# A change to a kernel

A Trainium2 kernel in raw Bass. Each change is traced through the code before it is run; then its result is given, and at the end why.

## The inputs

From the reference program:

~~~python
kernel_name = 'mk_prb_d1_jaxref_r4_2dd148'
~~~

The reference program's inputs, by name, type and shape:

~~~text
L0_attn_x: float32 [4, 1024, 256]
L0_attn_Wq: float32 [256, 256]
L0_attn_bq: float32 [256]
L0_attn_Wk: float32 [256, 256]
L0_attn_bk: float32 [256]
L0_attn_Wv: float32 [256, 256]
L0_attn_bv: float32 [256]
L0_attn_Wo: float32 [256, 256]
L0_attn_bo: float32 [256]
L0_ffn_router_w: float32 [16, 256]
L0_ffn_router_b: float32 [16]
L0_ffn_w1: float32 [1024, 256]
L0_ffn_b1: float32 [1024]
L0_ffn_w2: float32 [256, 1024]
L0_ffn_b2: float32 [256]
~~~

## The kernel

This version passes the check below. Parts that the changes do not touch are left out, as marked.

~~~python
from contextlib import ExitStack
import numpy as np
import concourse.bass as bass
from concourse import mybir
F32 = mybir.dt.float32
BF16 = mybir.dt.bfloat16
I32 = mybir.dt.int32
ALU = mybir.AluOpType
ACT = mybir.ActivationFunctionType
AX = mybir.AxisListType
P = 128
B, T, D = 4, 1024, 256
H, HD = 16, 16
F, NBLK, TOPK = 1024, 16, 4
NT = T // P
KB = D // P
FB = F // P
GH = 4
NG = H // GH
HALF = 512
QT = T // NG
VW = 2 * HD
# ... lines 23 to 25 left out
SROWS = KROWS + NPIECE
Q_PIECE = (0, 1, 2, 0, 1, 0)
K_PIECE = (0, 0, 0, 1, 1, 2)
BIG = 1e30
LOWEST = -3e38
EPS = 1e-5
# ... lines 32 to 38 stand in the diff
PROJ = [("proj", r, c) for r in range(4) for c in range(2)]
X_TURNS = [("xnT", u) for u in range(NT // 2)]
NEXT_ROW = {0: X_TURNS[0:2], 1: X_TURNS[2:4], 2: PROJ[0:1], 3: PROJ[1:2], 4: PROJ[2:3], 5: PROJ[3:4],
            7: PROJ[4:5], 8: PROJ[5:6], 9: PROJ[6:7], 10: PROJ[7:8]}
# ... lines 43 to 69 stand in the diff
DVE_FIRST, DVE_STEPS = 7, 31
# ... lines 71 to 81 stand in the diff
class Ring:
    def __init__(self, order, slots):
        self.order, self.slots, self.n = order, slots, 0
    def take(self, *what):
        assert self.order[self.n] == what, (self.order[self.n], what)
        self.n += 1
        return (self.n - 1) % self.slots, self.n - 1
    def end(self):
        assert self.n == len(self.order)
def block_kernel(nc, x, wqT, bq, wkT, bk, wvT, bv, woT, bo, rwT, rb, w1T, b1, w2T, b2,
                 cos_c, sin_c, ident_c, identb_c, tri_c, sel_c, piece_scratch, max_scratch, out):
    with ExitStack() as ctx:
        def sb(name, shape, dt=F32):
            return ctx.enter_context(nc.sbuf_tensor(name, shape, dt))
        def sem(name):
            return ctx.enter_context(nc.semaphore(name))
        s_bank = ctx.enter_context(nc.psum_tensor("s_bank", [P, S_SLOTS, HALF], F32))
        m_bank = ctx.enter_context(nc.psum_tensor("m_bank", [P, M_SLOTS, HALF], F32))
        o_bank = ctx.enter_context(nc.psum_tensor("o_bank", [P, 2, HALF], F32))
        x_sb = sb("x_sb", [P, NT, D])
        xnT = sb("xnT", [P, KB, T])
        yT = sb("yT", [P, KB, T])
        acc = sb("acc", [P, NT, D])
# ... lines 105 to 130 left out
        oT = sb("oT", [P, T])
        y_sb = sb("y_sb", [P, NT, D])
        unsel = sb("unsel", [P, NT, NBLK], BF16)
        unselT = sb("unselT", [P, T], BF16)
        logits = sb("logits", [P, NT, NBLK + TOPK])
# ... lines 136 to 145 left out
        mv = sb("mv", [P, NT, 2])
        rstd = sb("rstd", [P, NT])
        var = sb("var", [P, NT])
        guess = sb("guess", [P, NT], I32)
        square = sb("square", [P, NT])
        x_in = sem("x_in")
        acc_in = sem("acc_in")
        ident_in = sem("ident_in")
        bqk_in = sem("bqk_in")
        bias_in = sem("bias_in")
        wqk_in, wv_in, w1_in, w2_in, wo_in = (sem(n) for n in ("wqk_in", "wv_in", "w1_in", "w2_in", "wo_in"))
        mask_in = sem("mask_in")
        rope_in = sem("rope_in")
        ones_set = sem("ones_set")
        pad_set = sem("pad_set")
        ln_step = sem("ln_step")
        xn_ready = sem("xn_ready")
        acc_ready = sem("acc_ready")
        s_fill = sem("s_fill")
# ... lines 165 to 170 stand in the diff
        roped = sem("roped")
        high_done = sem("high_done")
        rest_done = sem("rest_done")
        mid_done = sem("mid_done")
        low_done = sem("low_done")
        pieces_out = [sem("pieces_out0"), sem("pieces_out1")]
        stacked = [sem("stacked0"), sem("stacked1")]
        unsel_ready = sem("unsel_ready")
        max_pcs = sem("max_pcs")
        max_out = sem("max_out")
        max_left = sem("max_left")
        max_rows = sem("max_rows")
        pv_done = sem("pv_done")
        o_out = sem("o_out")
        stored = sem("stored")
        x_rows = x.rearrange("(b t p) d -> b p t d", p=P, t=NT)
        out_rows = out.rearrange("(b t p) d -> b p t d", p=P, t=NT)
        scratch_out = max_scratch.rearrange("k (r n) -> (k r) n", n=P)
        def quarter(g):
            return slice(g * QT, (g + 1) * QT)
        def rope_pair(r):
            return rope_sb[:, r % 2, 0, :], rope_sb[:, r % 2, 1, :]
        block = ctx.enter_context(nc.Block())
        @block.sync
# ... lines 195 to 201 stand in the diff
            sp.dma_start(bqk_sb[:, 0, :], bq).then_inc(bqk_in, 16)
            sp.dma_start(bqk_sb[:, 1, :], bk).then_inc(bqk_in, 16)
            sp.dma_start(cos_sb[:], cos_c).then_inc(rope_in, 16)
            sp.dma_start(sin_sb[:], sin_c).then_inc(rope_in, 16)
            sp.dma_start(wv_sb[:, :, 0:D], wvT.rearrange("(k p) n -> p k n", p=P)).then_inc(wv_in, 16)
            sp.dma_start(wv_sb[:, :, D:D + NBLK], rwT.rearrange("(k p) n -> p k n", p=P)).then_inc(wv_in, 16)
# ... lines 208 to 218 left out
            def store_pieces(row, r):
                sp.wait_ge(low_done, row * 4 + r + 1)
                if r == 0:
                    for stack in stacked:
                        sp.nop(nofuse=True)
                        sp.wait_ge(stack, row * 2 * STACK_INC + BASE)
                sp.dma_start(piece_scratch[r], pieces[:, r % 2, :, :]).then_inc(pieces_out[r // 2], 16)
            def load_stacks(row, g, groups_done):
                mb = g // 2
                sp.wait_ge(pieces_out[mb], row * 32 + 32 + BASE)
                sp.nop(nofuse=True)
                if groups_done is not None:
                    sp.wait_ge(pv_done, groups_done * NU + BASE)
                for qk, stack, order in ((0, q_st, Q_PIECE), (1, k_st, K_PIECE)):
                    heads = piece_scratch[2 * mb + qk, (g % 2) * GH * HD:(g % 2 + 1) * GH * HD]
                    heads = heads.rearrange("(c d) k n -> k d c n", d=HD)
                    for t in range(NTERM):
                        sp.dma_start(stack[t * HD:(t + 1) * HD, g % 2, :, :],
                                     heads[order[t]]).then_inc(stacked[g % 2], 16)
            for r in range(2):
                store_pieces(0, r)
# ... lines 240 to 270 stand in the diff
                pool.wait_ge(turned, row * 4 + r + 1)
                if r == 0:
                    pool.wait_ge(rope_in, 32)
                _, y2 = rope_pair(r)
                nc.gpsimd.tensor_tensor(y2, y2, sin_sb[:], ALU.mult).then_inc(sin_done, 1)
            def low_piece(row, r):
                pool.wait_ge(mid_done, row * 4 + r + 1)
# ... lines 278 to 280 left out
            def rope_all(row):
                rope_sin(row, 0)
                rope_sin(row, 1)
                low_piece(row, 0)
                low_piece(row, 1)
                rope_sin(row, 2)
                rope_sin(row, 3)
                low_piece(row, 2)
                low_piece(row, 3)
            def place_maxima(b, g):
                pool.wait_ge(m_out, m_count(b, ("maxT", g)))
                pool.nop(nofuse=True)
                pool.dma_start(scratch_out, max_pcT[:]).then_inc(max_out, 16)
                pool.wait_ge(max_out, (b * NG + g + 1) * 16)
                pool.sem_inc(max_left, 1)
                pool.wait_ge(pv_done, (b * NG + max(g - 1, 0)) * NU + BASE)
# ... lines 297 to 299 left out
            pool.sem_inc(max_left, BASE)
            nc.gpsimd.memset(unselT[:], 0.0).then_inc(ones_set, 1)
            nc.gpsimd.memset(v_sb[:, :, :, HD:VW], 1.0).then_inc(ones_set, 1)
            pool.wait_ge(ones_set, 2)
            nc.gpsimd.memset(k_st[KROWS:P, :, :, :], 1.0).then_inc(ones_set, 1)
            pool.wait_ge(ones_set, 3)
            rope_all(0)
# ... lines 307 to 320 stand in the diff
            act.sem_inc(o_out, BASE)
            def bank_of(ring, count, *what):
                slot, n = ring.take(*what)
                act.wait_ge(s_fill, count + n + 1)
                return s_bank[:, slot, :]
            def high_piece(row, r):
                y, _ = rope_pair(r)
                act.wait_ge(roped, row * 4 + r + 1)
                if r == 2:
                    act.wait_ge(pieces_out[0], row * 32 + 32 + BASE)
                elif r == 0:
                    act.wait_ge(pieces_out[1], row * 32 + BASE)
                nc.scalar.activation(pieces[:, r % 2, 0, :], y, ACT.Copy).then_inc(high_done, 1)
            def mid_piece(row, r):
                _, y2 = rope_pair(r)
                act.wait_ge(rest_done, row * 4 + r + 1)
                nc.scalar.activation(pieces[:, r % 2, 1, :], y2, ACT.Copy).then_inc(mid_done, 1)
            def take_v(t, bank):
                nc.scalar.activation(v_sb[:, t, :, 0:HD], bank[:, 0:D].rearrange("p (h d) -> p h d", h=H),
                                     ACT.Copy).then_inc(s_out, 1)
            first = Ring(S_FIRST, S_SLOTS)
            for r in range(2):
                high_piece(0, r)
                mid_piece(0, r)
                act.wait_ge(ones_set, 2)
                for t in range(r * NT // 2, (r + 1) * NT // 2):
                    take_v(t, bank_of(first, 0, "v", t))
            for r in range(2, 4):
# ... lines 349 to 360 stand in the diff
                        for i in range(2):
                            m = 2 * u + i
                            last = nc.scalar.activation(hT[:, m, :], bank[:, i * QT:(i + 1) * QT], ACT.Relu,
                                                        bias=b1_sb[:, m:m + 1])
                        last.then_inc(s_out, 1)
                def take_o(g, c):
                    act.wait_ge(pv_done, b * NG * NU + g * NU + (4 if c == 0 else NU) + BASE)
                    nc.scalar.activation(oT[:, c * HALF:(c + 1) * HALF], o_bank[:, c, :],
                                         ACT.Copy).then_inc(o_out, 1)
                def exps(g, k):
                    c, j = UNITS[k]
                    w = (c + 1) * HALF - max(c * HALF, j * P)
                    act.wait_ge(pv_done, b * NG * NU + max(g * NU + k - P_SLOTS + 1, 0) + BASE)
                    for h in range(GH):
                        nc.scalar.activation(probs[:, k % P_SLOTS, h, 0:w], filled("score", g, k, h)[:, 0:w], ACT.Exp,
                                             scale=SCALE).then_inc(s_out, 1)
                act.wait_ge(bias_in, 16 * 5)
                hidden(0)
                hidden(1)
                for g in range(NG):
                    if g in (1, 3):
# ... lines 382 to 406 stand in the diff
            pe.sem_inc(pv_done, BASE)
            def s_bank_free(ring, count, *what):
                slot, n = ring.take(*what)
                pe.wait_ge(s_out, count + max(n - S_SLOTS + 1, 0) + BASE)
                return s_bank[:, slot, :]
            def turn_x(u, bank):
                for k in range(KB):
                    for i in range(2):
                        at = (2 * k + i) * P
                        last = nc.tensor.transpose(bank[:, at:at + P], x_sb[:, 2 * u + i, k * P:(k + 1) * P], ident[:])
                last.then_inc(m_fill, 1)
            def project(r, c, k, bank):
                mb, w = r // 2, (wq_sb, wk_sb)[r % 2]
                last = nc.tensor.matmul(bank, w[:, k, mb * P:(mb + 1) * P],
                                        xnT[:, k, c * HALF:(c + 1) * HALF], start=(k == 0), stop=(k == KB - 1))
                if k == KB - 1:
                    last.then_inc(m_fill, 1)
            def route(bank):
                for t in range(NT):
                    for k in range(KB):
                        last = nc.tensor.matmul(bank[:, t * NBLK:(t + 1) * NBLK], xnT[:, k, t * P:(t + 1) * P],
                                                wv_sb[:, k, D:D + NBLK], start=(k == 0), stop=(k == KB - 1))
                last.then_inc(m_fill, 1)
            def values(t, bank):
                for k in range(KB):
                    last = nc.tensor.matmul(bank[:, 0:D], xnT[:, k, t * P:(t + 1) * P], wv_sb[:, k, 0:D],
                                            start=(k == 0), stop=(k == KB - 1))
                last.then_inc(s_fill, 1)
            def turn_unselected(row, bank):
                pe.wait_ge(unsel_ready, row + 1)
                for t in range(NT):
                    last = nc.tensor.transpose(bank.bitcast(BF16)[0:NBLK, t * P:(t + 1) * P], unsel[:, t, :], identb[:])
                last.then_inc(m_fill, 1)
            def m_bank_free(ring, count, *what):
                slot, n = ring.take(*what)
                pe.wait_ge(m_out, count + max(n - M_SLOTS + 1, 0) + BASE)
# ... lines 443 to 449 left out
            pe.wait_ge(m_out, NT // 2 + BASE)
            for r in range(4):
# ... lines 452 to 455 left out
                if r == 1:
                    pe.wait_ge(wv_in, 32)
                    route(m_bank_free(mfirst, 0, "logits"))
                    for t in range(NT):
                        values(t, s_bank_free(sfirst, 0, "v", t))
            pe.wait_ge(mask_in, 48)
            turn_unselected(0, m_bank_free(mfirst, 0, "unselT"))
            pe.wait_ge(w1_in, 16)
            pe.wait_ge(w2_in, 16)
            pe.wait_ge(ones_set, 3)
# ... lines 466 to 478 stand in the diff
                        o = bank[:, i * QT:(i + 1) * QT]
# ... lines 480 to 499 stand in the diff
                    for n in range(first, end):
                        h, (i, c, w) = n % GH, MAXU[n // GH]
                        bank = m_free("max", g, n)
                        nc.tensor.matmul(bank[:, 0:w], q_st[0:KROWS, g % 2, h, i * P:(i + 1) * P],
                                         k_st[0:KROWS, g % 2, h, c * HALF:c * HALF + w],
                                         start=True, stop=True).then_inc(m_fill, 1)
                def turn_maxima(g, bank):
                    pe.wait_ge(max_pcs, b * NG + g + 1)
                    nc.tensor.transpose(bank.bitcast(BF16)[0:NPIECE * GH * NT, 0:P],
                                        max_pc[:].rearrange("p k r -> p (k r)"), identb[:]).then_inc(m_fill, 1)
                def turn_o(g, c):
                    pe.wait_ge(o_out, b * 2 * NG + 2 * g + c + 1 + BASE)
                    bank = m_free("oT", g, c)
                    for t in range(4):
                        last = nc.tensor.transpose(bank[:, t * P:(t + 1) * P],
                                                   oT[:, c * HALF + t * P:c * HALF + (t + 1) * P], ident[:])
                    last.then_inc(m_fill, 1)
                def scores(g, k, h):
                    c, j = UNITS[k]
                    q0 = max(c * HALF, j * P)
                    w = (c + 1) * HALF - q0
                    bank = s_free("score", g, k, h)
                    last = nc.tensor.matmul(bank[:, 0:w], k_st[0:SROWS, g % 2, h, j * P:(j + 1) * P],
                                            q_st[0:SROWS, g % 2, h, q0:q0 + w], start=True, stop=not diagonal(c, j))
                    if diagonal(c, j):
                        last = nc.tensor.matmul(bank[:, 0:P], tri_k, identb[:], start=False, stop=True)
                    last.then_inc(s_fill, 1)
                def pv(g, k):
# ... lines 528 to 533 stand in the diff
                        last = nc.tensor.matmul(o_bank[h * VW:(h + 1) * VW, c, q0:HALF], v_sb[:, j, g * GH + h, :],
# ... lines 535 to 565 stand in the diff
                                max_units(g + 1, k * GH + h, k * GH + h + 1)
                            if next_row and next_row[0][0][0] == "xnT":
                                what = next_row.pop(0)[0]
                                if h % 2 == 0:
                                    pe.wait_ge(xn_ready, (b + 1) * NT + 2 * what[1] + 2)
                                    turn_x(what[1], m_free(*what))
                            elif next_row and h % 2 == 1:
                                what, s = next_row.pop(0)
                                if what == ("proj", 0, 0) and s == 0:
                                    pe.wait_ge(m_out, m_count(b, ("xnT", NT // 2 - 1)))
# ... lines 576 to 584 stand in the diff
                        pv(g, k)
                ffn_tile(3, 0, m_free("ffn", 3, 0))
# ... lines 587 to 595 stand in the diff
                    bank = s_free("yT", u)
                    for t in range(4):
# ... lines 598 to 605 stand in the diff
                    for i in range(2):
                        t = 2 * u + i
                        for k in range(KB):
# ... lines 609 to 617 stand in the diff
            def plain():
# ... lines 619 to 625 stand in the diff
                dve.wait_ge(ln_step, done)
                plain()
                def next_step(ins):
                    nonlocal done
                    ins.then_inc(ln_step, 1)
                    done = done + 1
                    dve.wait_ge(ln_step, done)
                for t in range(NT):
                    nc.vector.bn_aggr(mv[:, t, :], stats[:, t, :]).then_inc(ln_step, 1)
                done = done + NT
                dve.wait_ge(ln_step, done)
# ... lines 637 to 646 left out
            def ln_apply():
                for t in range(NT):
                    nc.vector.tensor_scalar(x_sb[:, t, :], x_sb[:, t, :], mv[:, t, 0:1], rstd[:, t:t + 1],
                                            ALU.subtract, ALU.mult).then_inc(xn_ready, 1)
# ... lines 651 to 654 left out
            def take_xnT(u, bank):
                t = slice(2 * u * P, 2 * (u + 1) * P)
                nc.vector.tensor_copy(xnT[:, :, t], bank.rearrange("p (k n) -> p k n", k=KB)).then_inc(m_out, 1)
            def take_projection(r, c, bank, low_count):
                mb, qk = r // 2, r % 2
# ... lines 660 to 669 left out
            def route(bank, count, link):
# ... lines 671 to 675 left out
                for t in range(NT):
                    last = nc.vector.max(top8[:, t, :], logits[:, t, 0:NBLK])
# ... lines 678 to 680 left out
                for t in range(NT):
                    last = nc.vector.match_replace(marked[:, t, :], top4[:, t, :], logits[:, t, :], -LOWEST)
# ... lines 683 to 685 left out
            def take_unselected(bank):
                nc.vector.tensor_copy(unselT[0:NBLK, :], bank.bitcast(BF16)[0:NBLK, :]).then_inc(m_out, 1)
            def rope_sum(row, r, link):
                y, y2 = rope_pair(r)
                if r == 0:
                    dve.wait_ge(rope_in, 32)
                dve.wait_ge(turned, row * 4 + r + 1)
                link(nc.vector.tensor_tensor(y, y, cos_sb[:], ALU.mult))
                dve.wait_ge(sin_done, row * 4 + r + 1)
                nc.vector.tensor_tensor(y, y, y2, ALU.add).then_inc(roped, 1)
            def rest(row, r):
                y, y2 = rope_pair(r)
                dve.wait_ge(high_done, row * 4 + r + 1)
                nc.vector.tensor_tensor(y2, y, pieces[:, r % 2, 0, :], ALU.subtract).then_inc(rest_done, 1)
# ... lines 700 to 706 left out
            first = Ring(M_FIRST, M_SLOTS)
# ... lines 708 to 730 left out
            route(bank, first.n + BASE, first_link)
# ... lines 732 to 734 left out
            for r in range(2, 4):
                rope_sum(0, r, first_link)
                rest(0, r)
            bank = first_filled("unselT")
            dve.wait_ge(ones_set, 1)
# ... lines 740 to 747 stand in the diff
                def link(ins):
                    steps[0] += 1
                    ins.then_inc(dve_step, 1)
                    dve.wait_ge(dve_step, b * DVE_STEPS + DVE_FIRST + steps[0])
                def max_units(g, first, end):
                    for n in range(first, end):
                        h, (i, c, w) = n % GH, MAXU[n // GH]
                        bank = filled("max", g, n)
                        to = part_max[:, g % 2, h, i, c:c + 1]
                        if c * HALF + w == (i + 1) * P:
                            plain()
                            ins = nc.vector.tensor_tensor_reduce(bank[:, 0:w], bank[:, 0:w], tri[:, HALF - w:HALF],
                                                                 1.0, LOWEST, ALU.add, ALU.max, to)
                        else:
                            ins = nc.vector.tensor_reduce(to, bank[:, 0:w], AX.X, ALU.max)
                        ins.then_inc(m_out, 1)
                def split_maxima(g):
                    dve.wait_ge(m_out, m_count(b, ("max", g, NMAX - 1)))
                    link(nc.vector.tensor_reduce(row_max[:], part_max[:, g % 2].rearrange("p h i c -> p (h i) c"),
                                                 AX.X, ALU.max))
                    link(nc.vector.tensor_scalar(max_pc[:, 0, :], row_max[:], -1.0, None, ALU.mult))
                    link(nc.vector.scalar_tensor_tensor(max_rest[:], row_max[:], -1.0, max_pc[:, 0, :],
                                                        ALU.mult, ALU.subtract))
                    link(nc.vector.tensor_copy(max_pc[:, 1, :], max_rest[:]))
                    nc.vector.tensor_tensor(max_pc[:, 2, :], max_rest[:], max_pc[:, 1, :],
                                            ALU.subtract).then_inc(max_pcs, 1)
                def copy_maxima(g):
                    bank = filled("maxT", g)
# ... lines 776 to 785 stand in the diff
                    o = y_sb[:, 4 * c:4 * c + 4, g * GH * HD:(g + 1) * GH * HD].rearrange("p t (h d) -> p t h d", h=GH)
                    nc.vector.tensor_tensor(o, bank[:, :, :, 0:HD],
                                            recip[:, c, :, :, None].broadcast_to([P, 4, GH, HD]),
                                            ALU.mult).then_inc(m_out, 1)
                def next_half(r, c):
# ... lines 791 to 800 stand in the diff
                    copy_maxima(g)
# ... lines 802 to 853 stand in the diff
    angle = (np.arange(1, T + 1, dtype=np.float32)[:, None] * theta[None, :]).astype(np.float64)
    lane = np.arange(P) % (HD // 2)
    sign = np.where(np.arange(P) % HD < HD // 2, -1.0, 1.0)
    cos = np.cos(angle).T[lane].astype(np.float32)
    sin = (np.sin(angle).T[lane] * sign[:, None]).astype(np.float32)
    tri = np.zeros((P, HALF), np.float32)
    tri[:, HALF - P:] = np.where(np.arange(P)[None, :] > np.arange(P)[:, None], -BIG, 0.0)
    sel = np.zeros((P, FB, P), np.float32)
# ... lines 862 to 890 left out
~~~

## The check

Each version is built for the chip and then run in the instruction-level simulator with its race detector on. The run must end, and the outputs must be finite and agree with the reference within bounds. A version can fail by a data race, a semaphore race, a deadlock, NaN or inf, wrong values, a read of memory that it has not written, or a refusal by the build. The simulator fills memory that was never written with NaN and refuses most reads of bytes that still belong to an earlier tile.

## Change 1, to the kernel above

~~~diff
--- before.py
+++ after.py
@@ -32,7 +32,8 @@
 SCALE = 1.0 / float(HD) ** 0.5
 UNITS = [(c, j) for c in range(2) for j in range(NT) if j * P < (c + 1) * HALF]
 NU = len(UNITS)
-MAXU = [(i, c, min(HALF, (i + 1) * P - c * HALF)) for i in range(NT) for c in range(2) if c * HALF < (i + 1) * P]
+ALL_MAXU = [(i, c, min(HALF, (i + 1) * P - c * HALF)) for i in range(NT) for c in range(2) if c * HALF < (i + 1) * P]
+MAXU = [ALL_MAXU[n] for n in (2, 1, 3, 7, 4, 6, 8, 10, 11, 9, 0, 5)]
 NMAX = GH * len(MAXU)
 S_SLOTS, M_SLOTS, P_SLOTS = 3, 3, 3
 LAG = 2
@@ -43,27 +44,26 @@
 S_FIRST = [("v", t) for t in range(NT)]
 M_FIRST = X_TURNS + PROJ[0:4] + [("logits",)] + PROJ[4:8] + [("unselT",)]
 S_ORDER = [("hidden", q, u) for q in range(2) for u in range(FB // 2)]
-M_ORDER = [("max", 0, n) for n in range(16)]
-for _i in range(2):
-    M_ORDER += [("ffn", 0, _i)] + [("max", 0, n) for n in range(16 + 8 * _i, 24 + 8 * _i)]
-M_ORDER += [("max", 0, n) for n in range(32, NMAX)]
+M_ORDER = [("max", 0, n) for n in range(NMAX)]
 for _g in range(NG):
     M_ORDER += [("maxT", _g)]
     if _g in (0, 2):
         M_ORDER += [("ffn", 1 + _g // 2, i) for i in range(2)]
     else:
         S_ORDER += [("hidden", 2 + _g // 2, u) for u in range(FB // 2)]
+    if _g:
+        M_ORDER += [("oT", _g - 1, c) for c in range(2)]
     for _k in range(NU):
         S_ORDER += [("score", _g, _k, h) for h in range(GH)]
         if _g + 1 < NG:
             M_ORDER += [("max", _g + 1, n) for n in range(_k * GH, (_k + 1) * GH)]
         else:
             M_ORDER += NEXT_ROW.get(_k, [])
-        if _k == 3 and _g:
-            M_ORDER += [("oT", _g - 1, c) for c in range(2)]
 S_ORDER += [("v", t) for t in range(4)] + [("yT", u) for u in range(4)] + [("v", t) for t in range(4, NT)]
 M_ORDER += [("ffn", 3, 0), ("oT", 3, 0), ("oT", 3, 1), ("ffn", 3, 1), ("logits",)]
 M_ORDER += [("out", u) for u in range(NT // 2)] + [("unselT",)]
+S_LAST = [what for what in S_ORDER if what[0] != "v"]
+M_LAST = [what for what in M_ORDER if what[0] not in ("xnT", "proj", "logits", "unselT")]
 N_S, N_M = len(S_ORDER), len(M_ORDER)
 STACK_INC = 16 * 2 * NTERM
 BASE = 1
@@ -71,11 +71,17 @@
 RSQRT_MAGIC = float(0x5F3759DF)
 NEWTON = 4
 LN_STEPS = 2 * NT + 3 + 3 * NEWTON
+def is_last(b):
+    return isinstance(b, int) and b == B - 1
+def s_order(b):
+    return S_LAST if is_last(b) else S_ORDER
+def m_order(b):
+    return M_LAST if is_last(b) else M_ORDER
 def s_count(b, what=None):
-    n = S_ORDER.index(what) + 1 if what else 0
+    n = s_order(b).index(what) + 1 if what else 0
     return b * N_S + len(S_FIRST) + n + BASE
 def m_count(b, what=None):
-    n = M_ORDER.index(what) + 1 if what else 0
+    n = m_order(b).index(what) + 1 if what else 0
     return b * N_M + len(M_FIRST) + n + BASE
 def diagonal(c, j):
     return j * P >= c * HALF
@@ -165,6 +171,8 @@
         s_out = sem("s_out")
         m_fill = sem("m_fill")
         m_out = sem("m_out")
+        quarter_fill = sem("quarter_fill")
+        quarter_out = sem("quarter_out")
         dve_step = sem("dve_step")
         turned = sem("turned")
         sin_done = sem("sin_done")
@@ -195,7 +203,9 @@
         def _(sp):
             for count in (stored, *pieces_out, *stacked):
                 sp.sem_inc(count, BASE)
-            sp.dma_start(x_sb[:], x_rows[0]).then_inc(x_in, 16)
+            for h in range(2):
+                t = slice(h * NT // 2, (h + 1) * NT // 2)
+                sp.dma_start(x_sb[:, t, :], x_rows[0][:, t, :]).then_inc(x_in, 16)
             sp.dma_start(ident[:], ident_c).then_inc(ident_in, 16)
             sp.dma_start(wq_sb[:], wqT.rearrange("(k p) n -> p k n", p=P)).then_inc(wqk_in, 16)
             sp.dma_start(wk_sb[:], wkT.rearrange("(k p) n -> p k n", p=P)).then_inc(wqk_in, 16)
@@ -240,31 +250,36 @@
             load_stacks(0, 0, None)
             for r in range(2, 4):
                 store_pieces(0, r)
-            with sp.Fori(0, B) as b:
+            def batch_row(b):
                 sp.wait_ge(stored, b * 32 + BASE)
                 sp.nop(nofuse=True)
                 sp.dma_start(acc[:], x_rows[b]).then_inc(acc_in, 16)
                 load_stacks(b, 1, b * NG)
-                sp.wait_ge(m_out, m_count(b))
-                sp.nop(nofuse=True)
-                sp.dma_start(x_sb[:], x_rows[(b + 1) % B]).then_inc(x_in, 16)
+                if not is_last(b):
+                    sp.wait_ge(m_out, m_count(b))
+                    sp.nop(nofuse=True)
+                    sp.dma_start(x_sb[:], x_rows[b + 1]).then_inc(x_in, 16)
                 load_stacks(b, 2, b * NG + 1)
                 load_stacks(b, 3, b * NG + 2)
-                for r in range(2):
-                    store_pieces(b + 1, r)
-                load_stacks(b + 1, 0, b * NG + 3)
-                for r in range(2, 4):
-                    store_pieces(b + 1, r)
+                if not is_last(b):
+                    for r in range(2):
+                        store_pieces(b + 1, r)
+                    load_stacks(b + 1, 0, b * NG + 3)
+                    for r in range(2, 4):
+                        store_pieces(b + 1, r)
                 for h in range(2):
                     sp.wait_ge(m_out, m_count(b, ("out", 2 * h + 1)))
                     sp.nop(nofuse=True)
                     t = slice(h * NT // 2, (h + 1) * NT // 2)
                     sp.dma_start(out_rows[b, :, t, :], acc[:, t, :]).then_inc(stored, 16)
+            with sp.Fori(0, B - 1) as b:
+                batch_row(b)
+            batch_row(B - 1)
             sp.wait_ge(stored, B * 32 + BASE)
             sp.wait_ge(x_in, 16 * (B + 1))
-            for mb in range(2):
-                sp.wait_ge(pieces_out[mb], 32 * (B + 1) + BASE)
-            sp.wait_ge(stacked[0], (2 * B + 1) * STACK_INC + BASE)
+            for half in range(2):
+                sp.wait_ge(pieces_out[half], B * 32 + BASE)
+                sp.wait_ge(stacked[half], 2 * B * STACK_INC + BASE)
         @block.gpsimd
         def _(pool):
             def rope_sin(row, r):
@@ -307,14 +322,18 @@
             pool.wait_ge(low_done, 4)
             pool.wait_ge(bias_in, 16 * 5)
             nc.gpsimd.tensor_tensor(bo_sb[:], bo_sb[:], b2_sb[:], ALU.add).then_inc(ones_set, 1)
-            with pool.Fori(0, B) as b:
+            def batch_row(b):
                 pool.wait_ge(ones_set, 4)
                 pool.wait_ge(acc_in, b * 16 + 16)
                 nc.gpsimd.tensor_tensor(acc[:], acc[:], bo_sb[:, None, :].broadcast_to([P, NT, D]),
                                         ALU.add).then_inc(acc_ready, 1)
                 for g in range(NG):
                     place_maxima(b, g)
-                rope_all(b + 1)
+                if not is_last(b):
+                    rope_all(b + 1)
+            with pool.Fori(0, B - 1) as b:
+                batch_row(b)
+            batch_row(B - 1)
         @block.scalar
         def _(act):
             act.sem_inc(s_out, BASE)
@@ -349,12 +368,14 @@
                 high_piece(0, r)
                 mid_piece(0, r)
             first.end()
-            with act.Fori(0, B) as b:
-                ring = Ring(S_ORDER, S_SLOTS)
+            def batch_row(b):
+                ring = Ring(s_order(b), S_SLOTS)
                 def filled(*what):
                     return bank_of(ring, b * N_S + len(S_FIRST), *what)
                 def hidden(q):
-                    if q:
+                    if q == 1:
+                        act.wait_ge(quarter_fill, b * 2 + 2)
+                    elif q:
                         act.wait_ge(m_fill, m_count(b, ("ffn", q - 1, 1)))
                     for u in range(FB // 2):
                         bank = filled("hidden", q, u)
@@ -382,25 +403,30 @@
                         hidden(2 + g // 2)
                     for k in range(NU):
                         exps(g, k)
-                        if g == NG - 1 and k in (5, 7, 10):
+                        if g == NG - 1 and k in (5, 7, 10) and not is_last(b):
                             high_piece(b + 1, (5, 7, 10).index(k))
-                        if g == NG - 1 and k in (6, 8, 11):
+                        if g == NG - 1 and k in (6, 8, 11) and not is_last(b):
                             mid_piece(b + 1, (6, 8, 11).index(k))
                         if k == 6:
                             take_o(g, 0)
                     take_o(g, 1)
-                act.wait_ge(pv_done, (b + 1) * NG * NU + BASE)
-                for t in range(4):
-                    take_v(t, filled("v", t))
-                high_piece(b + 1, 3)
+                if not is_last(b):
+                    act.wait_ge(pv_done, (b + 1) * NG * NU + BASE)
+                    for t in range(4):
+                        take_v(t, filled("v", t))
+                    high_piece(b + 1, 3)
                 for u in range(4):
                     kb, h = u // 2, u % 2
                     nc.scalar.activation(yT[:, kb, h * HALF:(h + 1) * HALF], filled("yT", u), ACT.Identity,
                                          bias=bv_sb[:, kb:kb + 1]).then_inc(s_out, 1)
-                for t in range(4, NT):
-                    take_v(t, filled("v", t))
-                mid_piece(b + 1, 3)
+                if not is_last(b):
+                    for t in range(4, NT):
+                        take_v(t, filled("v", t))
+                    mid_piece(b + 1, 3)
                 ring.end()
+            with act.Fori(0, B - 1) as b:
+                batch_row(b)
+            batch_row(B - 1)
         @block.tensor
         def _(pe):
             pe.sem_inc(m_fill, BASE)
@@ -466,13 +492,21 @@
             pe.wait_ge(wo_in, 16)
             sfirst.end()
             mfirst.end()
-            with pe.Fori(0, B) as b:
-                sring, mring = Ring(S_ORDER, S_SLOTS), Ring(M_ORDER, M_SLOTS)
+            def batch_row(b, stacks_late=False):
+                sring, mring = Ring(s_order(b), S_SLOTS), Ring(m_order(b), M_SLOTS)
                 def s_free(*what):
                     return s_bank_free(sring, b * N_S + len(S_FIRST), *what)
                 def m_free(*what):
                     return m_bank_free(mring, b * N_M + len(M_FIRST), *what)
-                def hidden_unit(q, u, max_at=None):
+                def first_maxima(first, end, steps):
+                    at = iter(range(steps))
+                    def some():
+                        n = next(at)
+                        max_units(0, first + n * (end - first) // steps, first + (n + 1) * (end - first) // steps)
+                    return some
+                def nothing():
+                    pass
+                def hidden_unit(q, u, between=nothing):
                     bank = s_free("hidden", q, u)
                     for i in range(2):
                         m = 2 * u + i
@@ -480,20 +514,20 @@
                         for k in range(KB):
                             nc.tensor.matmul(o, w1_sb[:, k, m * P:(m + 1) * P], xnT[:, k, quarter(q)],
                                              start=(k == 0), stop=False)
-                            if max_at is not None:
-                                max_units(0, max_at + 2 * i + k, max_at + 2 * i + k + 1)
+                            between()
                         if q == 0 and u == 0 and i == 0:
                             pe.wait_ge(m_out, m_count(b))
                         last = nc.tensor.matmul(o, sel[:, m, :], unselT[:, quarter(q)], start=False, stop=True)
                     last.then_inc(s_fill, 1)
-                def ffn_tile(q, i, bank, k0=0, k1=FB):
-                    if k0 == 0 and i == 0:
-                        pe.wait_ge(s_out, s_count(b, ("hidden", q, FB // 2 - 1)))
+                def ffn_tile(q, i, bank, k0=0, k1=FB, between=nothing):
                     for k in range(k0, k1):
+                        if i == 0 and k % 2 == 0:
+                            pe.wait_ge(s_out, s_count(b, ("hidden", q, k // 2)))
                         last = nc.tensor.matmul(bank[:, 0:D], hT[:, k, i * P:(i + 1) * P], w2_sb[:, k, :],
                                                 start=(k == 0), stop=(k == FB - 1))
+                        between()
                     if k1 == FB:
-                        last.then_inc(m_fill, 1)
+                        last.then_inc(quarter_fill if q == 0 else m_fill, 1)
                 def max_units(g, first, end):
                     if first == 0:
                         pe.wait_ge(stacked[g % 2], (b * 2 + g // 2 + 1) * STACK_INC + BASE)
@@ -528,6 +562,8 @@
                     c, j = UNITS[k]
                     q0 = max(c * HALF, j * P) - c * HALF
                     pe.wait_ge(s_out, s_count(b, ("score", g, k, GH - 1)))
+                    if g == 0 and j == 0:
+                        pe.wait_ge(quarter_out, b * 2 + 2)
                     if j == 0:
                         pe.wait_ge(o_out, b * 2 * NG + max(2 * g - 1 + c, 0) + BASE)
                     for h in range(GH):
@@ -535,31 +571,37 @@
                                                 probs[:, k % P_SLOTS, h, 0:HALF - q0], start=(j == 0),
                                                 stop=(j == 4 * c + 3), tile_position=(0, h * VW))
                     last.then_inc(pv_done, 1)
+                between = nothing if stacks_late else first_maxima(0, 16, 4 * 4)
                 for u in range(4):
-                    hidden_unit(0, u, 4 * u)
+                    hidden_unit(0, u, between)
+                between = first_maxima(0, 24, 2 * FB) if stacks_late else first_maxima(16, 32, 2 * FB)
+                pe.wait_ge(o_out, b * 2 * NG + BASE)
                 for i in range(2):
-                    ffn_tile(0, i, m_free("ffn", 0, i))
-                    max_units(0, 16 + 8 * i, 24 + 8 * i)
+                    ffn_tile(0, i, o_bank[:, i, :], between=between)
+                between = first_maxima(24 if stacks_late else 32, NMAX, 4 * 4)
                 for u in range(4):
-                    hidden_unit(1, u, 32 + 4 * u)
+                    hidden_unit(1, u, between)
                 for g in range(NG):
                     if g in (0, 2):
                         q = 1 + g // 2
                         turn_bank, tile0 = m_free("maxT", g), m_free("ffn", q, 0)
-                        ffn_tile(q, 0, tile0, 0, 4)
+                        ffn_tile(q, 0, tile0, 0, 3)
                         turn_maxima(g, turn_bank)
-                        ffn_tile(q, 0, tile0, 4, FB)
+                        ffn_tile(q, 0, tile0, 3, FB)
                         ffn_tile(q, 1, m_free("ffn", q, 1))
                     else:
                         q = 2 + g // 2
                         hidden_unit(q, 0)
-                        hidden_unit(q, 1)
                         turn_maxima(g, m_free("maxT", g))
-                        hidden_unit(q, 2)
-                        hidden_unit(q, 3)
+                        for u in range(1, 4):
+                            hidden_unit(q, u)
+                    if g:
+                        turn_o(g - 1, 0)
+                        turn_o(g - 1, 1)
                     pe.wait_ge(max_rows, (b * NG + g + 1) * 16)
                     for k in range(NU):
-                        next_row = [(what, s) for what in NEXT_ROW.get(k, []) for s in range(2)] if g == NG - 1 else []
+                        work = NEXT_ROW.get(k, []) if g == NG - 1 and not is_last(b) else []
+                        next_row = [(what, s) for what in work for s in range(2)]
                         for h in range(GH):
                             scores(g, k, h)
                             if g + 1 < NG:
@@ -576,9 +618,6 @@
                                 if s == 0:
                                     bank = m_free(*what)
                                 project(*what[1:], s, bank)
-                        if k == 3 and g:
-                            turn_o(g - 1, 0)
-                            turn_o(g - 1, 1)
                         if k >= LAG:
                             pv(g, k - LAG)
                     for k in range(NU - LAG, NU):
@@ -587,9 +626,10 @@
                 turn_o(3, 0)
                 turn_o(3, 1)
                 ffn_tile(3, 1, m_free("ffn", 3, 1))
-                route(m_free("logits"))
-                for t in range(4):
-                    values(t, s_free("v", t))
+                if not is_last(b):
+                    route(m_free("logits"))
+                    for t in range(4):
+                        values(t, s_free("v", t))
                 pe.wait_ge(m_out, m_count(b, ("oT", 3, 1)))
                 for u in range(4):
                     kb, h = u // 2, u % 2
@@ -598,8 +638,9 @@
                         last = nc.tensor.transpose(bank[:, t * P:(t + 1) * P],
                                                    y_sb[:, 4 * h + t, kb * P:(kb + 1) * P], ident[:])
                     last.then_inc(s_fill, 1)
-                for t in range(4, NT):
-                    values(t, s_free("v", t))
+                if not is_last(b):
+                    for t in range(4, NT):
+                        values(t, s_free("v", t))
                 pe.wait_ge(s_out, s_count(b, ("yT", 3)))
                 for u in range(NT // 2):
                     bank = m_free("out", u)
@@ -609,9 +650,14 @@
                             last = nc.tensor.matmul(bank[:, i * D:(i + 1) * D], yT[:, k, t * P:(t + 1) * P],
                                                     wo_sb[:, k, :], start=(k == 0), stop=(k == KB - 1))
                     last.then_inc(m_fill, 1)
-                turn_unselected(b + 1, m_free("unselT"))
+                if not is_last(b):
+                    turn_unselected(b + 1, m_free("unselT"))
                 sring.end()
                 mring.end()
+            batch_row(0, stacks_late=True)
+            with pe.Fori(1, B - 1) as b:
+                batch_row(b)
+            batch_row(B - 1)
         @block.vector
         def _(dve):
             dve.sem_inc(m_out, BASE)
@@ -619,7 +665,9 @@
                 dve.nop(nofuse=True)
             def ln_stats(row, t):
                 if t == 0:
-                    dve.wait_ge(x_in, row * 16 + 16)
+                    dve.wait_ge(x_in, 16 if isinstance(row, int) else row * 16 + 32)
+                elif t == NT // 2 and isinstance(row, int):
+                    dve.wait_ge(x_in, 32)
                 nc.vector.bn_stats(stats[:, t, :], x_sb[:, t, :]).then_inc(ln_step, 1)
             def ln_factors(row):
                 done = row * LN_STEPS + NT
@@ -740,8 +788,8 @@
             take_unselected(bank)
             first.end()
             assert first_steps[0] == DVE_FIRST, first_steps[0]
-            with dve.Fori(0, B) as b:
-                ring = Ring(M_ORDER, M_SLOTS)
+            def batch_row(b):
+                ring = Ring(m_order(b), M_SLOTS)
                 steps = [0]
                 def filled(*what):
                     return bank_of(ring, b * N_M + len(M_FIRST), *what)
@@ -776,10 +824,14 @@
                     dve.wait_ge(max_left, b * NG + g + BASE)
                     nc.vector.tensor_copy(max_pcT[:], bank.bitcast(BF16)[0:NPIECE * GH * NT, 0:P]).then_inc(m_out, 1)
                 def add_ffn(q, i):
-                    bank = filled("ffn", q, i)
                     t = 2 * q + i
+                    if q == 0:
+                        dve.wait_ge(quarter_fill, b * 2 + i + 1)
+                        bank, done = o_bank[:, i, :], quarter_out
+                    else:
+                        bank, done = filled("ffn", q, i), m_out
                     dve.wait_ge(acc_ready, b + 1)
-                    nc.vector.tensor_tensor(acc[:, t, :], acc[:, t, :], bank[:, 0:D], ALU.add).then_inc(m_out, 1)
+                    nc.vector.tensor_tensor(acc[:, t, :], acc[:, t, :], bank[:, 0:D], ALU.add).then_inc(done, 1)
                 def normalise(g, c):
                     bank = filled("oT", g, c).rearrange("p (t h v) -> p t h v", t=4, h=GH)
                     link(nc.vector.reciprocal(recip[:, c], bank[:, :, :, HD]))
@@ -791,10 +843,10 @@
                     take_projection(r, c, filled("proj", r, c), (b + 1) * 4 + r - 1)
                     if c == 1:
                         turn_halves(r, m_count(b, ("proj", r, 1)))
-                max_units(0, 0, 16)
-                for i in range(2):
-                    add_ffn(0, i)
-                    max_units(0, 16 + 8 * i, 24 + 8 * i)
+                max_units(0, 0, 24)
+                add_ffn(0, 0)
+                max_units(0, 24, 32)
+                add_ffn(0, 1)
                 max_units(0, 32, NMAX)
                 for g in range(NG):
                     split_maxima(g)
@@ -802,52 +854,56 @@
                     if g in (0, 2):
                         add_ffn(1 + g // 2, 0)
                         add_ffn(1 + g // 2, 1)
-                    if g == NG - 1:
-                        break
-                    for k in range(NU):
+                    if g:
+                        normalise(g - 1, 0)
+                        normalise(g - 1, 1)
+                    for k in range(NU if g + 1 < NG else 0):
                         max_units(g + 1, k * GH, (k + 1) * GH)
-                        if k == 3 and g:
-                            normalise(g - 1, 0)
-                            normalise(g - 1, 1)
-                        if g == NG - 2 and k < NT:
-                            ln_stats(b + 1, k)
-                        if g == NG - 2 and k == NT:
-                            ln_factors(b + 1)
-                ln_apply()
-                for u in range(NT // 2):
-                    take_xnT(u, filled("xnT", u))
-                next_half(0, 0)
-                next_half(0, 1)
-                normalise(2, 0)
-                normalise(2, 1)
-                next_half(1, 0)
-                rope_sum(b + 1, 0, link)
-                next_half(1, 1)
-                rest(b + 1, 0)
-                rope_sum(b + 1, 1, link)
-                next_half(2, 0)
-                rest(b + 1, 1)
-                next_half(2, 1)
-                next_half(3, 0)
-                rope_sum(b + 1, 2, link)
-                next_half(3, 1)
-                rest(b + 1, 2)
-                rope_sum(b + 1, 3, link)
+                        if g == NG - 2 and not is_last(b):
+                            if k < NT:
+                                ln_stats(b + 1, k)
+                            elif k == NT:
+                                ln_factors(b + 1)
+                if not is_last(b):
+                    ln_apply()
+                    for u in range(NT // 2):
+                        take_xnT(u, filled("xnT", u))
+                    next_half(0, 0)
+                    next_half(0, 1)
+                    next_half(1, 0)
+                    rope_sum(b + 1, 0, link)
+                    next_half(1, 1)
+                    rest(b + 1, 0)
+                    rope_sum(b + 1, 1, link)
+                    next_half(2, 0)
+                    rest(b + 1, 1)
+                    next_half(2, 1)
+                    next_half(3, 0)
+                    rope_sum(b + 1, 2, link)
+                    next_half(3, 1)
+                    rest(b + 1, 2)
+                    rope_sum(b + 1, 3, link)
                 add_ffn(3, 0)
                 normalise(3, 0)
                 normalise(3, 1)
                 add_ffn(3, 1)
-                bank = filled("logits")
-                route(bank, m_count(b, ("logits",)), link)
-                rest(b + 1, 3)
-                dve.wait_ge(m_out, m_count(b, ("logits",)))
+                if not is_last(b):
+                    bank = filled("logits")
+                    route(bank, m_count(b, ("logits",)), link)
+                    rest(b + 1, 3)
+                dve.wait_ge(m_out, m_count(b, ("ffn", 3, 1)))
+                dve.wait_ge(quarter_out, b * 2 + 2)
                 for u in range(NT // 2):
                     bank = filled("out", u)
                     nc.vector.tensor_tensor(acc[:, 2 * u:2 * u + 2, :], acc[:, 2 * u:2 * u + 2, :],
                                             bank.rearrange("p (i n) -> p i n", i=2), ALU.add).then_inc(m_out, 1)
-                take_unselected(filled("unselT"))
+                if not is_last(b):
+                    take_unselected(filled("unselT"))
+                    assert steps[0] == DVE_STEPS, steps[0]
                 ring.end()
-                assert steps[0] == DVE_STEPS, steps[0]
+            with dve.Fori(0, B - 1) as b:
+                batch_row(b)
+            batch_row(B - 1)
 def constants():
     theta = np.power(np.float32(2500), (np.float32(-2.0) * np.arange(HD // 2, dtype=np.float32) / np.float32(HD)),
                      dtype=np.float32)
~~~

### Trace

1. Hunks in order.
- `MAXU` becomes a permutation of `ALL_MAXU`.
- `M_ORDER` loses the two `("ffn", 0, i)` turns and moves `oT` of g-1 to before group g's units. `S_LAST` and `M_LAST` are added.
- `s_count` and `m_count` choose an order by row.
- New semaphores `quarter_fill` and `quarter_out`.
- SP: the first load of `x_sb` is split into two DMAs, both on `x_in`. The row loop becomes `Fori(0, B - 1)` plus a static last row, and the closing waits change.
- Pool and ACT: last row peeled; `hidden(1)` waits on `quarter_fill`.
- PE: rows 0 and B-1 peeled; quarter 0 of the ffn goes to `o_bank`; maxima are interleaved through `between`; `turn_o` is earlier; `pv` gets a wait on `quarter_out`.
- DVE: `ln_stats` waits on `x_in` with new thresholds; `add_ffn(0, i)` reads `o_bank`; `normalise` is earlier; the wait before the `out` adds changes; last row peeled.

2. `MAXU`. `ALL_MAXU` has i=0..3 with c=0 (indices 0-3), then pairs for i=4..7 (indices 4-11), 12 in all. The tuple (2,1,3,7,4,6,8,10,11,9,0,5) names each once. NMAX = 48 = NU*GH, so `range(_k * GH, (_k + 1) * GH)` over 12 units still covers it. Each entry carries its own i, c and w, so `part_max[:, g % 2, h, i, c:c + 1]` is still filled completely. Closed.

3. Do the ring orders match the takes? PE in group 0: `maxT`, `ffn 1 0`, `ffn 1 1`, then max of group 1. Group 1: `maxT`, `oT 0 0`, `oT 0 1`, then max. Group 3: `maxT`, `oT 2 0`, `oT 2 1`, then `NEXT_ROW`. DVE takes `copy_maxima`, `add_ffn`, `normalise(g - 1, ·)`, then max or `take_xnT`: the same order. In the last row PE's `work` is empty and `M_LAST` drops xnT, proj, logits and unselT, as DVE does. `S_LAST` drops only v, as ACT and PE do. Earlier rows contribute N_S and N_M each, so `b * N_M` holds at b=3.

4. `between` counts. Row 0: the first four hidden units carry none. The ffn has 2*8 = 16 steps over 0..24: step 0 gives 0..1, step 1 gives 1..3, the last gives 22..24. Then 4*4 steps carry 24..48. Other rows: 0..16, 16..32, 32..48, one per step. `if first == 0` fires at step 0 only and waits on `stacked[0]`. DVE consumes 0..24, `add_ffn(0, 0)`, 24..32, `add_ffn(0, 1)`, 32..48. PE makes at most max turns 0..23 ahead of the first `quarter_fill` increment and 0..31 ahead of the second, and DVE takes these before the add that waits for it, so the different interleaving makes no cycle.

5. `o_bank` as the ffn target. Before writing: `pe.wait_ge(o_out, b * 2 * NG + BASE)`, so ACT has copied out all eight halves of the previous row. Each tile has its own bank i and begins with `start=(k == 0)`. DVE waits `quarter_fill >= b * 2 + i + 1`. Could `pv` of group 0 overwrite the tile before DVE reads it? `if g == 0 and j == 0: pe.wait_ge(quarter_out, b * 2 + 2)` comes before the first write of both c. `quarter_out` reaches that after both adds, which need only earlier PE work and `acc_ready`. Closed.

6. `hT` reuse. ACT's `hidden(1)` waits `quarter_fill >= b * 2 + 2`, after the last matmul of tile 1. The finer wait `s_count(b, ("hidden", q, k // 2))` at even k covers `hT[:, 2u]` and `hT[:, 2u+1]`. With k0=3, block 3 was covered by the wait at k=2, and k=4 and k=6 wait again. Closed.

7. Earlier `turn_o`. It waits for `take_o(g-1, 1)`, which waits for all `pv` of g-1, already issued. ACT's next writes to `oT` wait on `pv_done` of group g, later in PE order than the transposes, and the Trainium skill's tensor-engine page has matmuls complete in program order. No cycle.

8. DVE links: split_maxima 4*4 and normalise 2 per group are unchanged in number, so 31 stays in full rows; the assertion is skipped in the last. The `out` adds wait for `ffn 3 1` on `m_out` and `b * 2 + 2` on `quarter_out`, which between them cover all eight `add_ffn` writes of `acc`.

9. SP closing counts: `x_in` gets 32 + 3*16 = 80 = 16*(B+1). `pieces_out` gets 32 for each of 4 rows. `stacked[0]` and `stacked[1]` each get 2 loads a row, 8 = 2*B. All agree. PE's `Fori(1, B - 1)` runs rows 1 and 2.

10. The split load of `x_sb`. SP issues both halves with no wait between: `sp.dma_start(x_sb[:, t, :], x_rows[0][:, t, :]).then_inc(x_in, 16)` for tiles 0-3 and then 4-7. DVE, row 0: `dve.wait_ge(x_in, 16 if isinstance(row, int) else row * 16 + 32)`. For row 0 this is 16, while the total in flight is 32. Which increments make up the 16? The Trainium skill's DMA page says each DMA adds its 16 as separate +1 writes from engines that finish independently, that DMAs on one queue do not complete in order, and that two in flight on one semaphore let a wait pass before the first has landed. For instance, 10 from the first half and 6 from the second meet the wait, and `bn_stats` then reads tile 0 before all its partitions have landed.

11. Does something else hold it? The second DMA has no wait before it in the added loop. The wait at `t == NT // 2` asks for the full 32 but comes after the reads of tiles 0-3. The row 0 call to `ln_stats` is in lines left out; the only use for the integer branch is row 0, since the peeled last row makes no `ln_stats` call. Before the change one DMA met the 16. Elsewhere the printed waits ask for the full sum of what is in flight: `rope_in` 32, `wv_in` 32, `mask_in` 48, `pieces_out` 32, `STACK_INC`. This one alone asks for a part.

12. Register rows: row=1 waits 48, row=2 waits 64, row=3 waits 80. The next x load is held by `m_out >= m_count(b)`, and the previous total has been consumed by then, so one DMA is in flight. Only the first load has the fault.

13. Weighing. Rings, counts, `o_bank` handoffs and peeled rows close. The open place is `x_in >= 16` with two DMAs of 16 outstanding, a wait that either DMA's increments can meet. It is met at the first instructions of row 0 on DVE. A race detector that follows semaphore increments is expected to report it as a semaphore race; the data race on `x_sb` is its consequence. The remaining chance of a pass is that the simulator treats same-queue DMAs as completing in order.

Verdict before the run: it fails with a semaphore race (chance of passing: 23 in 100).

### Result

The version failed with a semaphore race.

~~~text
SemaphoreRace: DVE (I-7825) waits for semaphore $100 x_in >= 16, which can be met by SP (I-57) (incremented it to 16) and also by SP (I-58) (incremented it to 32): on hardware the wait may pass after either.
~~~

## Trying a fix

Steps 10 and 11 found this fault: DVE I-7825 is the row 0 wait `x_in >= 16`, and SP I-57 and I-58 are the two half loads. The second half needs its own semaphore, which keeps the early start; waiting for 32 would give it up.

~~~diff
--- before.py
+++ after.py
@@ -156,4 +156,5 @@
         square = sb("square", [P, NT])
         x_in = sem("x_in")
+        x_late = sem("x_late")
         acc_in = sem("acc_in")
         ident_in = sem("ident_in")
@@ -206,5 +207,5 @@
             for h in range(2):
                 t = slice(h * NT // 2, (h + 1) * NT // 2)
-                sp.dma_start(x_sb[:, t, :], x_rows[0][:, t, :]).then_inc(x_in, 16)
+                sp.dma_start(x_sb[:, t, :], x_rows[0][:, t, :]).then_inc((x_in, x_late)[h], 16)
             sp.dma_start(ident[:], ident_c).then_inc(ident_in, 16)
             sp.dma_start(wq_sb[:], wqT.rearrange("(k p) n -> p k n", p=P)).then_inc(wqk_in, 16)
@@ -277,5 +278,6 @@
             batch_row(B - 1)
             sp.wait_ge(stored, B * 32 + BASE)
-            sp.wait_ge(x_in, 16 * (B + 1))
+            sp.wait_ge(x_in, 16 * B)
+            sp.wait_ge(x_late, 16)
             for half in range(2):
                 sp.wait_ge(pieces_out[half], B * 32 + BASE)
@@ -666,7 +668,7 @@
             def ln_stats(row, t):
                 if t == 0:
-                    dve.wait_ge(x_in, 16 if isinstance(row, int) else row * 16 + 32)
+                    dve.wait_ge(x_in, row * 16 + 16)
                 elif t == NT // 2 and isinstance(row, int):
-                    dve.wait_ge(x_in, 32)
+                    dve.wait_ge(x_late, 16)
                 nc.vector.bn_stats(stats[:, t, :], x_sb[:, t, :]).then_inc(ln_step, 1)
             def ln_factors(row):
~~~

Only the first half can now meet `x_in >= 16`, and `x_late >= 16` guards tiles 4 to 7. Later loads take `x_in` to 32, 48 and 64, matching `row * 16 + 16` and the closing `16 * B`. The count risk is small. The first fault stopped the run on row 0, so the rebuilt rings, the `o_bank` handoff and the peeled rows have yet to be exercised in full; a hidden fault there is the main risk. Chance of passing: 77 in 100.

The patched version passed the check.

The pass bears out the forecast and its counts. The patch cures the fault: each half now has its own count, and the early start on tiles 0 to 3 stays. It gives up none of the change and adds one semaphore and one closing wait. That `x_late` is waited for before tile 4 is read rests on the row 0 call of `ln_stats`, which stands in lines left out; the pass fits it. The feared hidden fault did not show, though the rings, the `o_bank` handoff and the peeled rows were not tested one by one, and the patched version was not run on a chip.

## Why change 1 failed

An increment that a wait did not count is safe if it is ordered after the wait or after the increments counted; here the second half was ordered after neither. The Trainium skill's DMA page gives the ground. Before the change one load met the 16, and the next is held by `m_count(b)`.

A chip would be exposed too: the page reports stale partitions on trn2 from this pattern. Not run on a chip.

The trace in hindsight. The forecast was right, by the true cause. Step 10 decided it, and step 11 found no order between the two loads. Step 11 rested on a call to `ln_stats` in left-out lines, and step 8 on left-out `route` links; the message confirms the first by naming DVE's wait for 16. The result settles step 13's doubt whether the checker would treat loads of one queue as ordered: for this wait on these two loads it does not. The patched version leaves the other hunks' handoffs as they were, and the check accepts them there.

To carry over. When several DMAs raise one semaphore, as after a load is split, check every wait on it: a threshold below the sum then in flight names no particular DMA. To wait for a part, give it its own semaphore, or order the other increments after the wait or after the increments that it counts; otherwise wait for the whole sum.
